# A change to a kernel

A Trainium2 kernel in raw Bass. Each change is traced through the code before it is run; then its result is given, and at the end why.

## The inputs

The reference program's inputs, by name, type and shape:

~~~text
L0_attn_x: float32 [4, 1024, 256]
L0_attn_Wq_down: float32 [256, 1024]
L0_attn_Wk_down: float32 [256, 1024]
L0_attn_Wv_down: float32 [256, 1024]
L0_attn_Wq_up_c: float32 [64, 8]
L0_attn_Wq_up_e: float32 [64, 8]
L0_attn_Wk_up_c: float32 [64, 8]
L0_attn_Wk_up_e: float32 [64, 8]
L0_attn_Wv_up: float32 [64, 16]
L0_attn_Wc: float32 [256, 256]
L0_ffn_router_w: float32 [8, 256]
L0_ffn_router_b: float32 [8]
L0_ffn_temperature: float32 [1]
L0_ffn_wg: float32 [8, 256, 512]
L0_ffn_wp: float32 [8, 256, 512]
L0_ffn_wo: float32 [8, 512, 256]
~~~

## The kernel

This version passes the check below. Parts that the changes do not touch are left out, as marked.

~~~python
import numpy as np
import concourse.bass as bass
from concourse import mybir
from contextlib import ExitStack
from collections import defaultdict
B, T, C, H, L, DH = 4, 1024, 256, 16, 64, 16
N = B * T
E, FF = 8, 512
NU = 16
GB = ((0, 1, 2), (3,))
GI = tuple(len(g) * T // 128 for g in GB)
HT = tuple(2 * n + E - 1 for n in GI)
HM = max(HT)
TILES = [(hf, i) for hf in range(2) for i in range(HT[hf])]
NT = len(TILES)
WSZ = 2 * FF * 2 + 4 * C
STEPS = [(q, kb) for q in range(2) for kb in range(4 * q + 4)]
ROWS = (0, 2, 4, 6, 1, 5, 3, 7)
BANKS = (([(7, 0, 512, 0)], 28, 1), ([(7, 512, 1024, 0)], 29, 1), ([(6, 0, 512, 0)], 15, 1),
         ([(4, 512, 640, 0), (6, 512, 896, 128)], 11, 4), ([(5, 0, 512, 0)], 23, 1),
         ([(1, 0, 256, 0), (5, 512, 768, 256)], 18, 4), ([(4, 0, 512, 0)], 8, 1), ([(3, 0, 512, 0)], 24, 1),
         ([(0, 0, 128, 0), (2, 0, 384, 128)], 3, 4))
MAXES = [(p, *bank) for p in range(2) for bank in BANKS]
EDGE = [n for n, (q, kb) in enumerate(STEPS) if kb >= 4 * q]
class Plan:
    def __init__(self):
        self.order, self.at, self.count = [], {}, defaultdict(int)
        self.bank, self.before, self.left, self.held, self.turn = {}, {}, [None] * 3, [False] * 3, 0
        self.score = {}
    def mark(self, sem, *key):
        self.count[sem] += 1
        self.at[key] = self.count[sem]
    def add(self, *item):
        self.order.append(item)
    def job(self, *key):
        while self.held[self.turn % 3]:
            self.turn += 1
        k = self.turn % 3
        self.turn += 1
        self.held[k] = True
        self.bank[key], self.before[key] = k, self.left[k]
        self.mark("pe_x", "x", *key)
    def sjob(self, *key):
        self.score[key] = len(self.score)
    def emptied(self, who, *key):
        k = self.bank[key]
        self.held[k], self.left[k] = False, (who, *key)
        self.mark("act_x" if who == "A" else "dve_x", "f", *key)
class Lane:
    def __init__(self, most=1000):
        self.items, self.most = [], most
    def add(self, key, gen, weight, begin, end):
        self.items.append([key, gen, weight, begin, end, 0.0])
    def upto(self, col):
        for _ in range(self.most):
            if not self.items:
                return
            it = self.items[0]
            if it[3] >= col or it[5] >= it[2] * (col - it[3]) / (it[4] - it[3]):
                return
            try:
                it[5] += next(it[1])
            except StopIteration:
                self.items.pop(0)
    def finish(self, key):
        while any(it[0] == key for it in self.items):
            try:
                next(self.items[0][1])
            except StopIteration:
                self.items.pop(0)
def plan():
    p = Plan()
    add, mark, job, emptied, sjob = p.add, p.mark, p.job, p.emptied, p.sjob
    def fold():
        for i in range(3):
            for a in range(2):
                add("fold", i, a)
                job("fold", i, a)
                emptied("A", "fold", i, a)
        for i in range(3):
            add("we", i)
            job("we", i)
            emptied("D", "we", i)
    def router_weights():
        add("rw")
        job("rw0")
        emptied("D", "rw0")
        job("rw1")
        emptied("A", "rw1")
        job("rw2")
        emptied("D", "rw2")
    def project(u):
        for ph in range(4):
            for ch in range(2):
                add("pj", u, ch, ph)
                if ph == 0:
                    sjob("pj", u, ch)
                    mark("pool_rope", "A", u, ch)
                elif ph == 2:
                    mark("pool_rope", "B", u, ch)
                    mark("pool_rope", "C", u, ch)
                elif ph == 3:
                    mark("act_part", "h", u, ch)
                    mark("pool_rope", "D", u, ch)
                yield 1
        add("pd", u)
    def values(b):
        for i in range(4):
            add("v", b, i)
            sjob("v", b, i)
            yield 1
    def maxima(u):
        for n in range(len(MAXES)):
            add("m", u, n)
            for a in range(2):
                job("m", u, n, a)
            for a in range(2):
                emptied("D", "m", u, n, a)
            yield 1
        add("mm", u)
        yield 0.5
        add("mt", u)
        job("mt", u)
        emptied("D", "mt", u)
        yield 0.6
    def rstd(key):
        mark("rs", "rs", *key)
        add("rs0", *key)
        yield 0.6
        add("rs1", *key)
    def batch_end(b):
        for i in range(5):
            if i < 4:
                add("et", b, i)
                if b < B - 1:
                    sjob("et", b, i)
                else:
                    job("et", b, i)
                    emptied("A", "et", b, i)
                yield 0.8
            if i == 0:
                continue
            for n in (2 * i - 2, 2 * i - 1):
                add("ep", b, n)
                job("ep", b, n)
                emptied("D", "ep", b, n)
                yield 1.0
        yield from rstd(("e", b, 8))
        add("en", b)
        yield 1.5
        add("el", b)
    def route(hf):
        for r in range(3):
            for part in "abcdefghi":
                add("r", hf, r, part)
                if part in "abgi":
                    mark("act_fn", "fn", hf, r, part)
                if part in "ab":
                    mark("dve_fn", "fv", hf, r, part)
                if part in "dfh":
                    job("r", hf, r, part)
                if part in "egi":
                    emptied("D", "r", hf, r, chr(ord(part) - 1))
                yield 1
        for part in "jklmnopq":
            add("r", hf, 3, part)
            if part == "j":
                mark("act_fn", "fn", hf, 3, part)
                mark("dve_fn", "fv", hf, 3, part)
            if part == "n":
                job("r", hf, 3, part)
            if part == "o":
                emptied("D", "r", hf, 3, "n")
            yield 1
        for i in range(8 * GB[hf][0], 8 * GB[hf][0] + GI[hf]):
            add("sc", hf, i)
            yield 1
    def clear_rows():
        for hf in range(2):
            for h in range(HT[hf]):
                add("z", hf, h)
                yield 1
    pending, late = [], []
    def values_product():
        u, n = late.pop(0)
        add("pv", u, n)
        q, kb = STEPS[n]
        if kb == 4 * q + 3:
            add("oc", u, q)
            pending.append((u, q))
    def attend(u, spread):
        cols = 0
        for n, (q, kb) in enumerate(STEPS):
            w = 512 - max(0, kb * 128 - q * 512)
            for pr in range(2):
                add("s", u, n, pr)
                sjob("s", u, n, pr)
                spread(cols + (0.35, 0.484)[pr] * w)
            turn_out()
            if len(late) == 2:
                values_product()
            cols += w
            late.append((u, n))
            spread(cols)
    def turn_out():
        while pending:
            u, q = pending.pop(0)
            add("ot", u, q)
            job("ot", u, q)
            emptied("D", "ot", u, q)
    def run(gen):
        for _ in gen:
            pass
    def after(gen):
        lanes[2].finish(("e", 2))
        lanes[4].finish(("z", 0))
        yield from gen
    U = 4608
    lanes = [Lane(1), Lane(), Lane(1), Lane(1), Lane()]
    lanes[4].add(("z", 0), clear_rows(), sum(HT), U * 1, U * 11)
    lanes[3].add(("r", 0), after(route(0)), 57, U * 13.07, U * 14.785)
    for u in range(NU):
        if u + 2 < NU:
            lanes[0].add(("p", u + 2), project(u + 2), 8, U * u - 1785 * (u > 0), U * u + 3214)
        if u + 1 < NU:
            lanes[1].add(("m", u + 1), maxima(u + 1), 19.1, U * u - 900 * (u > 0), U * (u + 1) - 900)
        if u % 4 == 2 and u // 4 + 1 < B:
            lanes[2].add(("v", u // 4 + 1), values(u // 4 + 1), 4, U * u, U * u + 4000)
        if u % 4 == 0 and u:
            lanes[2].add(("e", u // 4 - 1), batch_end(u // 4 - 1), 14, U * u + 1503, U * u + (2.0 if u < 12 else 0.674) * U)
    base = 0
    def spread(cols):
        for lane in lanes:
            lane.upto(base + cols)
    fold()
    run(project(0))
    router_weights()
    run(values(0))
    run(project(1))
    run(maxima(0))
    for u in range(NU):
        b = u // 4
        if u >= 14:
            add("fw", u)
        if u % 4 == 1 and b >= 1 and b + 1 < B:
            add("xt", b + 1)
        attend(u, spread)
        base += U
        if u == 13:
            lanes[4].finish(("z", 0))
            lanes[2].finish(("e", 2))
        lanes[0].finish(("p", u + 2))
        lanes[1].finish(("m", u + 1))
        if u % 4 == 3:
            lanes[2].finish(("v", b + 1))
    while late:
        values_product()
        turn_out()
    lanes[3].finish(("r", 0))
    add("moe")
    def combine(hf, groups):
        i0 = 8 * GB[hf][0]
        n1 = i0 + sum(groups)
        add("cw", hf)
        for n in range(i0, min(i0 + 3, n1)):
            add("cg", n)
            yield 1
        for size in groups:
            for i in range(size):
                if i0 + i + 3 < n1:
                    add("cg", i0 + i + 3)
                add("ca", hf, i0 + i, i)
                yield 1
            yield from rstd(("c", hf, size))
            for i in range(size):
                add("co", i0 + i, i)
                mark("act_co" if i % 2 else "dve_co", "co", i0 + i)
                if i % 4 == 3:
                    yield 1
            i0 += size
    def rest():
        yield from batch_end(B - 1)
        yield from route(1)
    early, late = rest(), combine(0, (24,))
    done = [0, 0]
    def other(j):
        if j < HT[0] + 2:
            if done[0] < 1.272 * j:
                done[0] += 1
                next(early, None)
            if j == HT[0] - 7:
                run(early)
        elif j >= HT[0] + 3:
            if done[1] < 1.051 * (j - HT[0] - 2.5):
                done[1] += 1
                next(late, None)
    def turn_x(j):
        add("tx", j)
        job("tx", j)
        emptied("D", "tx", j)
    def split(j, n):
        add("sp", j, n)
# ... lines 303 to 332 left out
    def __init__(self, e):
        self.e, self.past = e, {}
    def wait_ge(self, sem, value):
        if self.past.get(sem.name, 0) < value:
            self.past[sem.name] = value
            self.e.wait_ge(sem, value)
def program(nc, x, xT, wdT, wup_q, wup_k, wup_v, wc, cst, rope, rwT, rb, temp, wg, wp, wo, xs0, xs1, ys0, ys1, out):
    f32, f32r, bf, i32 = mybir.dt.float32, mybir.dt.float32r, mybir.dt.bfloat16, mybir.dt.int32
    ALU = mybir.AluOpType
    ACT = mybir.ActivationFunctionType
    AX = mybir.AxisListType.X
    NEG = -3.0e38
    xs, ys = (xs0, xs1), (ys0, ys1)
    pl_ = plan()
    order, at = pl_.order, pl_.at
    ctx = ExitStack()
    with ctx:
        def sb(name, shape, dt=f32, c=ctx):
            return c.enter_context(nc.sbuf_tensor(name, shape, dt))
        def sem(name):
            return ctx.enter_context(nc.semaphore(name))
        pe_x, pe_s, pe_pv, pe_up = (sem(n) for n in ("pe_x", "pe_s", "pe_pv", "pe_up"))
        act_x, act_s, act_o, act_part, act_fn, act_ln, act_w, act_relu, act_ca, act_co, act_xh = (
            sem("act_" + n) for n in ("x", "s", "o", "part", "fn", "ln", "w", "relu", "ca", "co", "xh"))
        dve_x, dve_mm, dve_init, dve_we, dve_c, dve_ve, dve_nm, dve_lg, dve_fn, dve_z2, dve_mask, dve_pos, dve_wgt, dve_eid, dve_co, dve_yg, dve_wl, dve_h = (
            sem("dve_" + n) for n in ("x", "mm", "init", "we", "c", "ve", "nm", "lg", "fn", "z2", "mask", "pos",
                                      "wgt", "eid", "co", "yg", "wl", "h"))
        pool_rope, pool_init, pool_nrm, pool_wl, pool_tri = (sem("pool_" + n) for n in ("rope", "init", "nrm", "wl", "tri"))
        d_cst, d_c, d_x, d_z, d_fw, d_o = (sem("d_" + n) for n in ("cst", "c", "x", "z", "fw", "o"))
        d_w, d_kq, d_m, d_g, d_one = ([sem(f"d_{n}{i}") for i in range(3)] for n in ("w", "kq", "m", "g", "one"))
        d_xt, d_sc, d_sw = ([sem(f"d_{n}{i}") for i in range(2)] for n in ("xt", "sc", "sw"))
        d_y = [[sem(f"d_y{hf}{i}") for i in range(2)] for hf in range(2)]
        d_cb = [sem(f"d_cb{i}") for i in range(4)]
        S = [ctx.enter_context(nc.psum_tensor(f"S{i}", [128, 2, 512], f32)) for i in range(2)]
        O = ctx.enter_context(nc.psum_tensor("O", [128, 512], f32))
        X = ctx.enter_context(nc.psum_tensor("X", [128, 3, 512], f32))
        CST = sb("CST", [128, 3, 128])
        ident, upper, ones = (CST[:, i, :] for i in range(3))
        x1 = sb("x1", [128, 32, 256])
        wgt = sb("wgt", [128, 2, 32])
        posi = sb("posi", [128, 2, 32], i32)
        lg = sb("lg", [128, 32, E])
        RBT = sb("RBT", [128, E + 2])
        RW = sb("RW", [128, 2, E])
        eidx = sb("eidx", [1, 2, HM], i32)
        rt = [sb(f"rt{i}", [128, 24, E]) for i in range(8)]
        rs = [sb(f"rs{i}", [128, 24]) for i in range(8)]
        re_ = [sb(f"re{i}", [128, 3 * E]) for i in range(8)]
        rei = sb("rei", [128, E], i32)
        IOT = sb("IOT", [128, HM])
# ... lines 383 to 386 left out
        REV = sb("REV", [128, E])
        st6 = sb("st6", [128, 2, 6])
        mv = sb("mv", [128, 24, 2])
        lnr = [sb(f"lnr{i}", [128, 24]) for i in range(4)]
        yn1 = sb("yn1", [128, 2048])
        WC = sb("WC", [128, 2, C + E])
        UP = sb("UP", [128, 3, 32])
        ot = sb("ot", [128, 512])
# ... lines 395 to 397 left out
        BM = sb("BM", [128, 4, 128], bf)
        mm_ = sb("mm", [128, 32])
# ... lines 400 to 403 left out
        def xt_(n):
            return sb(n, [128, 2, T], c=att)
        def kq_(n):
            return sb(n, [128, 2, 2, T], c=att)
# ... lines 408 to 412 left out
        RP = sb("RP", [128, 2, T], c=att)
        WE = sb("WE", [128, 2, 3 * C + E], c=att)
        tr, tq, t1 = (sb(n, [128, 2, 512], c=att) for n in ("tr", "tq", "t1"))
        ph, pl = (n[:, :, :].rearrange("p a t -> p (a t)") for n in (tr, t1))
# ... lines 417 to 420 left out
        with ExitStack() as before:
            FT, WCT = sb("FT", [128, 3, 2, C], c=before), sb("WCT", [128, 2, C], c=before)
        P = sb("P", [128, 2, 3, 2, 512], c=att)
        V1 = sb("V1", [128, 8, H, 17], c=att)
        XT, V, KQ, WD = [XT0, XT1], [V0, V1], [KQ0, KQ1, KQ2], [WD0, WD1, WD2]
        yn = [yn0, yn1[:, :].rearrange("p (i c) -> p i c", i=8)]
        att.close()
        W = sb("W", [128, E * WSZ])
        WH, WL = sb("WH", [128, 3, 2 * FF]), sb("WL", [128, 3, 2 * FF])
# ... lines 430 to 433 left out
        def bank(*key):
            return X[:, pl_.bank[key], :]
        def claim(q, *key):
            was = pl_.before[key]
            if was:
                q.wait_ge(act_x if was[0] == "A" else dve_x, at["f", *was[1:]])
            return bank(*key)
        def half(*key):
            return S[pl_.score[key] % 2]
        def claim_half(q, *key):
            k = pl_.score[key]
            if k >= 2:
                q.wait_ge(act_s, k - 1)
            return half(*key)
        def scored(*key):
            return pl_.score[key] + 1
        def width(n):
            q, kb = STEPS[n]
            off = max(0, kb * 128 - q * 512)
            return q, kb, off, 512 - off
        def bcast_e(v, n):
            return v.unsqueeze(2).to_broadcast([128, n, E])
        def route_views(hf):
            nb, ni, i0 = len(GB[hf]), GI[hf], 8 * GB[hf][0]
            l = lg[:, i0:i0 + ni, :]
            l4 = l.rearrange("p (b i) e -> p b i e", b=nb)
            R = [r[:, 0:ni, :] for r in rt]
            Q = [r[:, 0:ni] for r in rs]
            Z = [r[:, 0:E] for r in re_]
            Z2 = [r[:, 0:nb * E] for r in re_]
            return nb, ni, i0, l, l4, R, Q, Z, Z2
        def fetched(j):
            return d_g[j % 3], 16 * (j // 3 + 1)
        def wslot(j, n):
            return (2 * j + n) % 3
# ... lines 469 to 583 left out
        def _(e):
            q = Queue(e)
            q.wait_ge(d_cst, 32)
            for kind, *a in order:
# ... lines 588 to 603 left out
                elif kind == "rw":
                    b = claim(q, "rw0")
# ... lines 606 to 614 left out
                    b = claim(q, "rw2")
                    q.wait_ge(act_x, at["f", "rw1"])
                    q.wait_ge(dve_x, at["f", "rw0"])
                    for c in range(2):
                        for h in range(2):
                            t = e.matmul(b[:, c * E:c * E + E], WCT[:, h, c * 128:c * 128 + 128], WE[:, h, 768:776], start=h == 0, stop=h == 1)
                    t.then_inc(pe_x, 1)
                elif kind == "pj":
                    u, ch, phase = a
                    if phase:
# ... lines 625 to 627 left out
                    q.wait_ge(d_xt[n % 2], 16 * (n // 2 + 1))
                    q.wait_ge(dve_x, at["f", "we", 1])
                    for kt in range(2):
                        t = e.matmul(b[:, 0, :], WE[:, kt, g * 128:g * 128 + 128], XT[n % 2][:, kt, ch * 512:ch * 512 + 512],
                                     start=kt == 0, stop=kt == 1)
                    t.then_inc(pe_s, 1)
                elif kind == "v":
                    n, i = a
                    b = claim_half(q, "v", n, i)
                    q.wait_ge(d_xt[n % 2], 16 * (n // 2 + 1))
                    q.wait_ge(dve_x, at["f", "rw0"])
                    for h in range(2):
                        j = 256 * i + 128 * h
                        for kt in range(2):
                            t = e.matmul(b[:, h, 0:264], XT[n % 2][:, kt, j:j + 128], WE[:, kt, 512:776], start=kt == 0, stop=kt == 1)
                    t.then_inc(pe_s, 1)
# ... lines 644 to 664 left out
                elif kind == "s":
                    u, n, pr = a
                    s = u % 3
                    qh, kb, off, w = width(n)
# ... lines 669 to 672 left out
                    for h in range(2):
                        rows = slice(64 * h, 64 * h + 50)
                        t = e.matmul(b[:, h, 0:w], KQ[s][rows, 1, pr, kb * 128:kb * 128 + 128].bitcast(f32r),
                                     KQ[s][rows, 0, pr, qh * 512 + off:qh * 512 + 512].bitcast(f32r), start=True, stop=True)
                    t.then_inc(pe_s, 1)
                elif kind == "pv":
                    u, n = a
                    b, g, k = u // 4, u % 4, 12 * u + n
                    qh, kb, off, w = width(n)
                    q.wait_ge(act_s, scored("s", u, n, 1))
                    if n in EDGE:
                        q.wait_ge(pool_tri, 2 * (8 * u + EDGE.index(n) + 1))
                    q.wait_ge(act_s, scored("v", b, 3))
                    if kb == 0:
                        q.wait_ge(act_o, 2 * u + qh)
                    for j in range(4):
                        t = e.matmul(O[32 * j:32 * j + 17, off:512], V[b % 2][:, kb, g * 4 + j, :], P[:, j // 2, k % 3, j % 2, 0:w],
# ... lines 690 to 784 left out
        def _(e):
            q = Queue(e)
            e.preload_act_table_set("natural_log_exp_and_others")
            for kind, *a in order:
                if kind == "fold":
                    i, h = a
                    q.wait_ge(pe_x, at["x", "fold", i, h])
                    e.copy(FT[:, i, h, :], bank("fold", i, h)[:, 0:256]).then_inc(act_x, 1)
                elif kind == "rw":
                    q.wait_ge(pe_x, at["x", "rw1"])
                    e.copy(WCT[:, :, :], bank("rw1").rearrange("p (a c) -> p a c", a=2)).then_inc(act_x, 1)
                elif kind == "pj":
                    u, ch, phase = a
                    cs = slice(ch * 512, ch * 512 + 512)
                    if phase == 0:
                        q.wait_ge(pe_s, scored("pj", u, ch))
                        if u:
                            q.wait_ge(pool_rope, at["B", u - 1, ch])
                        e.copy(tq[:, ch, :], half("pj", u, ch)[:, 0, :]).then_inc(act_s, 1)
                    elif phase == 3:
                        q.wait_ge(pool_rope, at["C", u, ch])
                        e.copy(ph[:, cs].bitcast(f32r), t1[:, ch, :]).then_inc(act_part, 1)
                elif kind == "v":
                    b, i = a
                    b2 = half("v", b, i)
                    q.wait_ge(pe_s, scored("v", b, i))
                    q.wait_ge(dve_init, 2)
                    if b >= 2:
# ... lines 813 to 816 left out
                elif kind == "s":
                    u, n, pr = a
                    g = 12 * u + n
                    w = width(n)[3]
                    q.wait_ge(pe_s, scored("s", u, n, pr))
                    if g >= 3:
                        q.wait_ge(pe_pv, g - 2)
                    elif g == 0:
                        q.wait_ge(pe_x, at["x", "rw2"])
                    e.activation(P[:, pr, g % 3, :, 0:w], half("s", u, n, pr)[:, :, 0:w], ACT.Exp, scale=0.25).then_inc(act_s, 1)
                elif kind == "oc":
# ... lines 828 to 911 left out
        def _(e):
            q = Queue(e)
            chained = 0
            def link(t):
                nonlocal chained
                chained += 1
                t.then_inc(dve_c, 1)
            def linked():
                q.wait_ge(dve_c, chained)
            def red(out, in_, op):
                linked()
                link(e.tensor_reduce(out, in_, AX, op))
            def tt(out, in0, in1, op):
                linked()
                link(e.tensor_tensor(out, in0, in1, op))
            def ts(out, in0, s1, op0):
                linked()
                link(e.tensor_scalar(out, in0, s1, None, op0))
# ... lines 930 to 937 left out
            for kind, *a in order:
                if kind == "we":
# ... lines 940 to 942 left out
                    for ct in range(2):
# ... lines 944 to 948 left out
                        else:
                            t = e.tensor_copy(WE[:, ct, 512:768], src)
                    t.then_inc(dve_x, 1)
                elif kind == "rw":
                    q.wait_ge(pe_x, at["x", "rw0"])
                    for kt in range(2):
                        t = e.scalar_tensor_tensor(out=WE[:, kt, 768:776], in0=bank("rw0")[:, 0:E], scalar=-1.0 / C, in1=RW[:, kt, :],
                                                   op0=ALU.mult, op1=ALU.add)
                    t.then_inc(dve_x, 1)
                    q.wait_ge(pe_x, at["x", "rw2"])
                    e.tensor_copy(WC[:, :, C:C + E], bank("rw2")[:, 0:2 * E].rearrange("p (c e) -> p c e", c=2)).then_inc(dve_x, 1)
                    link(e.tensor_scalar(RBT[:, E:E + 1], RBT[:, E:E + 1], 0.1, None, ALU.max))
                    linked()
# ... lines 962 to 1060 left out
                    def over_i(z):
                        return z.unsqueeze(2).to_broadcast([128, nb, 8, E])
                    def first_best(gates, best, hot):
                        rev = REV[:, :].unsqueeze(1).to_broadcast([128, ni, E])
                        red(best, gates, ALU.max)
                        tt(hot, gates, bcast_e(best, ni), ALU.is_equal)
                        tt(R[4], hot, rev, ALU.mult)
                        red(Q[3], R[4], ALU.max)
                        tt(hot, R[4], bcast_e(Q[3], ni), ALU.is_equal)
# ... lines 1070 to 1210 left out
        def _(e):
# ... lines 1212 to 1214 left out
            e.iota(IOT[:, :], pattern=[[1, HM]], base=0, channel_multiplier=0, allow_small_or_imprecise_dtypes=True).then_inc(pool_init, 1)
            e.iota(REV[:, :], pattern=[[-1, E]], base=E, channel_multiplier=0, allow_small_or_imprecise_dtypes=True).then_inc(pool_init, 1)
            for kind, *a in order:
                if kind == "pj":
                    u, ch, phase = a
                    cs = slice(ch * 512, ch * 512 + 512)
                    if phase == 0:
                        q.wait_ge(act_s, scored("pj", u, ch))
                        q.wait_ge(d_c, 80)
                        if u:
                            q.wait_ge(d_kq[(u - 1) % 3], 192 * ((u - 1) // 3 + 1))
                        e.tensor_tensor(t1[:, ch, :], tq[:, ch, :], RP[:, 0, cs], ALU.mult).then_inc(pool_rope, 1)
                    elif phase == 2:
                        q.wait_ge(d_sw[ch], 128 * (u + 1))
# ... lines 1229 to 1234 left out
                elif kind == "s":
                    u, n, pr = a
                    if n in EDGE:
                        g = 12 * u + n
                        q.wait_ge(act_s, scored("s", u, n, pr))
                        e.affine_select(P[:, pr, g % 3, :, 0:128], P[:, pr, g % 3, :, 0:128], pattern=[[0, 2], [1, 128]],
                                        compare_op=ALU.is_ge, fill=zero, base=0, channel_multiplier=-1).then_inc(pool_tri, 1)
                elif kind == "en":
                    b, = a
                    q.wait_ge(dve_nm, b + 1)
                    for i in range(8):
                        z = x1[:, b * 8 + i, :]
                        e.tensor_scalar(z, z, lnr[1][:, i:i + 1], lnr[3][:, i:i + 1], ALU.mult, ALU.add).then_inc(pool_nrm, 1)
                elif kind == "sc":
                    hf, i = a
                    q.wait_ge(pool_nrm, 8 * (GB[hf][-1] + 1))
                    q.wait_ge(d_z, 16 * NT)
                    q.wait_ge(dve_pos, 2 * hf + 2)
# ... lines 1253 to 1282 left out
_OUT = ((B, T, C), "float32")
def kernel(**inputs):
# ... lines 1285 to 1302 left out
    rope = c(np.tile(np.repeat(rope[perm], 2, 0), (4, 1, 1)))
# ... lines 1304 to 1315 left out
    aps = {k: nc.dram_tensor(k, v.shape, f32, kind="ExternalInput").ap() for k, v in arrays.items()}
    for n in ("xs0", "xs1", "ys0", "ys1"):
        aps[n] = nc.dram_tensor(n, (HT[int(n[2])] * 128, C), f32, kind="Internal").ap()
    aps["out"] = nc.dram_tensor("out", (N, C), f32, kind="ExternalOutput").ap()
# ... lines 1320 to 1323 left out
~~~

## The check

Each version is built for the chip and then run in the instruction-level simulator with its race detector on. The run must end, and the outputs must be finite and agree with the reference within bounds. A version can fail by a data race, a semaphore race, a deadlock, NaN or inf, wrong values, a read of memory that it has not written, or a refusal by the build. The simulator fills memory that was never written with NaN and refuses most reads of bytes that still belong to an earlier tile. The race detector takes semaphore waits and drains, with what follows from them, as order. Queue order serves between TensorE's matmuls and transposes, except in the row-tile case below; on another engine it does not order a compute instruction's write after an earlier compute instruction's read, whatever the distance. It also counts as data races, when nothing orders them, two engines on one PSUM bank and 32-partition quadrant, reads included; two matmuls from different row tiles of one tiling mode into one bank and quadrant; and two Pool instructions in which different Q7 cores both read or both write the same 16 partitions, the cores being counted from each operand's start partition. A wait on an engine's compute instruction covers its earlier compute instructions. Most reads of SBUF or PSUM bytes last written under another tensor's name are refused, padding included.

## Change 1, to the kernel above

~~~diff
--- before.py
+++ after.py
@@ -22,6 +22,7 @@
          ([(0, 0, 128, 0), (2, 0, 384, 128)], 3, 4))
 MAXES = [(p, *bank) for p in range(2) for bank in BANKS]
 EDGE = [n for n, (q, kb) in enumerate(STEPS) if kb >= 4 * q]
+NEVER, LATE, U, AHEAD = 1 << 60, 200, 4608, 700
 class Plan:
     def __init__(self):
         self.order, self.at, self.count = [], {}, defaultdict(int)
@@ -46,28 +47,26 @@
         k = self.bank[key]
         self.held[k], self.left[k] = False, (who, *key)
         self.mark("act_x" if who == "A" else "dve_x", "f", *key)
-class Lane:
-    def __init__(self, most=1000):
-        self.items, self.most = [], most
-    def add(self, key, gen, weight, begin, end):
-        self.items.append([key, gen, weight, begin, end, 0.0])
-    def upto(self, col):
-        for _ in range(self.most):
-            if not self.items:
-                return
-            it = self.items[0]
-            if it[3] >= col or it[5] >= it[2] * (col - it[3]) / (it[4] - it[3]):
-                return
-            try:
-                it[5] += next(it[1])
-            except StopIteration:
-                self.items.pop(0)
-    def finish(self, key):
-        while any(it[0] == key for it in self.items):
-            try:
-                next(self.items[0][1])
-            except StopIteration:
-                self.items.pop(0)
+class Model:
+    def __init__(self):
+        self.now = dict(P=0, A=0, D=0, G=0)
+        self.end, self.s, self.x, self.open = {}, [], [], False
+    def run(self, engine, ready, took, *key):
+        self.now[engine] = max(self.now[engine], ready) + took
+        done = self.now[engine] + LATE
+        if key:
+            self.end[key] = done
+        return done
+    def of(self, *key):
+        return self.end.get(key, NEVER)
+    def half(self):
+        return NEVER if self.open else self.s[-2] if len(self.s) > 1 else 0
+    def banks(self, n=1):
+        k = len(self.x) + n - 4
+        return self.x[k] if k >= 0 else 0
+def width(n):
+    q, kb = STEPS[n]
+    return 512 - max(0, kb * 128 - q * 512)
 def plan():
     p = Plan()
     add, mark, job, emptied, sjob = p.add, p.mark, p.job, p.emptied, p.sjob
@@ -81,48 +80,99 @@
             add("we", i)
             job("we", i)
             emptied("D", "we", i)
+    t = Model()
+    def spaced(begin, end, n):
+        return [begin + (end - begin) * i / n for i in range(n)]
     def router_weights():
-        add("rw")
+        yield lambda: 0, -30000
+        add("rw", 0)
         job("rw0")
         emptied("D", "rw0")
         job("rw1")
         emptied("A", "rw1")
+        e = t.run("P", 0, 700)
+        t.x.append(t.run("D", e, 200, "rw0"))
+        t.x.append(t.run("A", e, 590, "rw1"))
+        yield lambda: t.of("rw1"), -20000
+        add("rw", 1)
         job("rw2")
         emptied("D", "rw2")
-    def project(u):
-        for ph in range(4):
+        t.x.append(t.run("D", t.run("P", 0, 500), 600))
+    def projections():
+        for u in range(NU):
+            when = spaced(U * (u - 2) - 2600, U * (u - 2) + 1600, 4) if u > 1 else spaced(-40000 + 20000 * u, -39000 + 20000 * u, 4)
             for ch in range(2):
-                add("pj", u, ch, ph)
-                if ph == 0:
-                    sjob("pj", u, ch)
+                for kt in range(2):
+                    yield (t.half, lambda: 0)[kt], when[2 * ch + kt]
+                    add("pj", u, ch, kt)
+                    e = t.run("P", (t.half, lambda: 0)[kt](), 860)
+                    t.open = not kt
+                    if kt == 0:
+                        sjob("pj", u, ch)
+                        continue
+                    a = t.run("A", e, 480)
+                    t.s.append(a)
                     mark("pool_rope", "A", u, ch)
-                elif ph == 2:
-                    mark("pool_rope", "B", u, ch)
-                    mark("pool_rope", "C", u, ch)
-                elif ph == 3:
-                    mark("act_part", "h", u, ch)
-                    mark("pool_rope", "D", u, ch)
-                yield 1
-        add("pd", u)
-    def values(b):
-        for i in range(4):
-            add("v", b, i)
-            sjob("v", b, i)
-            yield 1
-    def maxima(u):
-        for n in range(len(MAXES)):
-            add("m", u, n)
-            for a in range(2):
-                job("m", u, n, a)
-            for a in range(2):
-                emptied("D", "m", u, n, a)
-            yield 1
-        add("mm", u)
-        yield 0.5
-        add("mt", u)
-        job("mt", u)
-        emptied("D", "mt", u)
-        yield 0.6
+                    t.run("G", a, 1225)
+                    ropes.append((u, ch, 2, a + 2300))
+    def rotary():
+        while True:
+            if not ropes:
+                yield (lambda: ropes[0][3] if ropes else NEVER), 0
+                continue
+            u, ch, phase, ready = ropes[0]
+            yield lambda: ropes[0][3], -9000
+            ropes.pop(0)
+            add("pj", u, ch, phase)
+            if phase == 2:
+                mark("pool_rope", "B", u, ch)
+                mark("pool_rope", "C", u, ch)
+                t.run("G", ready, 1225)
+                ropes.append((u, ch, 3, t.run("G", 0, 1225)))
+                ropes.sort(key=lambda r: r[3])
+            else:
+                mark("act_part", "h", u, ch)
+                mark("pool_rope", "D", u, ch)
+                d = t.run("G", t.run("A", ready, 520), 1225)
+                parts[u] += 1
+                if parts[u] == 2:
+                    add("pd", u)
+                    t.end["kq", u] = max(d, t.of("s", u - 3) if u > 2 else 0) + 4500
+    def values():
+        for b in range(B):
+            when = spaced(U * (4 * b - 2), U * 4 * b - 1500, 8) if b else spaced(-25000, -24000, 8)
+            for i in range(4):
+                for h in range(2):
+                    yield (lambda: max(t.half(), t.of("rw0")), lambda: 0)[h], when[2 * i + h]
+                    add("v", b, i, h)
+                    e = t.run("P", 0 if h else t.half(), 880)
+                    t.open = not h
+                    if h:
+                        t.s.append(t.run("A", e, 680, "v", b))
+                    else:
+                        sjob("v", b, i)
+    def maxima():
+        for u in range(NU):
+            when = spaced(U * (u - 1) - 900, U * u - 1100, 20) if u else spaced(-10000, -9000, 20)
+            for n, (_, segments, _, _) in enumerate(MAXES):
+                yield lambda: max(t.of("kq", u), t.banks(2) - 250), when[n]
+                add("m", u, n)
+                edges = sum(k1 == (qb + 1) * 128 for qb, _, k1, _ in segments)
+                e = t.run("P", max(t.of("kq", u), t.banks(2) - 250), 300 + 110 * edges)
+                for a in range(2):
+                    job("m", u, n, a)
+                for a in range(2):
+                    emptied("D", "m", u, n, a)
+                    t.x.append(t.run("D", e, 600))
+            add("mm", u)
+            t.run("D", 0, 270, "mm", u)
+            yield lambda: max(t.of("mm", u), t.banks()), when[19]
+            add("mt", u)
+            job("mt", u)
+            emptied("D", "mt", u)
+            d = t.run("D", t.run("P", max(t.of("mm", u), t.banks()), 110), 400)
+            t.x.append(d)
+            t.end["m", u] = d + 2300
     def rstd(key):
         mark("rs", "rs", *key)
         add("rs0", *key)
@@ -146,9 +196,43 @@
                 emptied("D", "ep", b, n)
                 yield 1.0
         yield from rstd(("e", b, 8))
-        add("en", b)
-        yield 1.5
+        for i in range(8):
+            add("en", b, i)
+            yield 0.2
         add("el", b)
+    def batch_ends():
+        for b in range(B - 1):
+            when = spaced(U * (4 * b + 4) + 1500, U * (4 * b + 4) + (U * 2 if b < 2 else 3100), 22)
+            for i in range(5):
+                if i < 4:
+                    yield lambda: max(t.of("ot", 4 * b + 3, 1), t.half()), when[3 * i]
+                    add("et", b, i)
+                    sjob("et", b, i)
+                    a = t.run("A", t.run("P", t.half(), 440), 480, "et", b, i)
+                    t.s.append(a)
+                if i == 0:
+                    continue
+                for n in (2 * i - 2, 2 * i - 1):
+                    yield lambda: max(t.of("et", b, i - 1), t.banks()), when[3 * i - 2 + n % 2]
+                    add("ep", b, n)
+                    job("ep", b, n)
+                    emptied("D", "ep", b, n)
+                    t.x.append(t.run("D", t.run("P", t.banks(), 880), 550))
+                    t.run("D", 0, 500)
+            mark("rs", "rs", "e", b, 8)
+            yield lambda: t.now["P"] + 500, when[13]
+            add("rs0", "e", b, 8)
+            d = t.run("A", t.run("D", 0, 200), 400)
+            yield lambda: d, when[13]
+            add("rs1", "e", b, 8)
+            d = t.run("D", d, 1600)
+            for i in range(8):
+                yield lambda: d, when[14 + i]
+                add("en", b, i)
+                t.run("G", d, 560)
+            yield lambda: d, when[21]
+            add("el", b)
+            t.run("D", d, 600, "batch", b)
     def route(hf):
         for r in range(3):
             for part in "abcdefghi":
@@ -176,87 +260,86 @@
             add("sc", hf, i)
             yield 1
     def clear_rows():
-        for hf in range(2):
-            for h in range(HT[hf]):
-                add("z", hf, h)
-                yield 1
-    pending, late = [], []
-    def values_product():
-        u, n = late.pop(0)
-        add("pv", u, n)
-        q, kb = STEPS[n]
-        if kb == 4 * q + 3:
-            add("oc", u, q)
-            pending.append((u, q))
-    def attend(u, spread):
-        cols = 0
-        for n, (q, kb) in enumerate(STEPS):
-            w = 512 - max(0, kb * 128 - q * 512)
-            for pr in range(2):
-                add("s", u, n, pr)
-                sjob("s", u, n, pr)
-                spread(cols + (0.35, 0.484)[pr] * w)
-            turn_out()
-            if len(late) == 2:
-                values_product()
-            cols += w
-            late.append((u, n))
-            spread(cols)
-    def turn_out():
-        while pending:
-            u, q = pending.pop(0)
-            add("ot", u, q)
-            job("ot", u, q)
-            emptied("D", "ot", u, q)
+        rows = [(hf, h) for hf in range(2) for h in range(HT[hf])]
+        for (hf, h), when in zip(rows, spaced(U, U * 11, len(rows))):
+            yield lambda: 0, when
+            add("z", hf, h)
+        t.end["z",] = 0
+    def first_route():
+        when = spaced(U * 13.07, U * 14.785, 60)
+        at_ = 0
+        for i, _ in enumerate(route(0)):
+            yield lambda: max(at_, t.of("z"), t.of("batch", 2)), when[min(i, 59)]
+            at_ = t.now["P"] + 700
+    def scores():
+        for u in range(NU):
+            yield lambda: max(t.of("kq", u), t.of("m", u)), None
+            b = u // 4
+            if u >= 14:
+                add("fw", u)
+            if u % 4 == 1 and b >= 1 and b + 1 < B:
+                add("xt", b + 1)
+            for n in range(12):
+                w = width(n)
+                for pr in range(2):
+                    k = 12 * u + n
+                    yield lambda: max(t.half(), t.of("v", b), t.of("pv", k - 3) if k > 2 else 0), None
+                    add("s", u, n, pr)
+                    a = t.run("A", t.run("P", t.half(), 20 + w * 0.55, "s", u), 50 + w * 1.667, "e", k)
+                    sjob("s", u, n, pr)
+                    t.s.append(a)
+                    t.end["p", k] = t.run("G", a, 410) if n in EDGE else a
+                    t.cols += w / 2
+    def products():
+        for u in range(NU):
+            for n, (q, kb) in enumerate(STEPS):
+                k, g = 12 * u + n, 2 * u + q
+                yield lambda: max(t.of("p", k) if t.of("e", k) < NEVER and full(u, n) else NEVER,
+                                  t.of("oc", g - 1) if kb == 0 and g else 0,
+                                  t.of("ot", *divmod(g - 1, 2)) if kb == 4 * q + 3 and g else 0), -300
+                add("pv", u, n)
+                e = t.run("P", t.of("p", k), 60 + width(n) * 1.72, "pv", k)
+                if kb == 4 * q + 3:
+                    add("oc", u, q)
+                    t.run("A", e, 590, "oc", g)
+    def full(u, n):
+        return ("s", u, n, 1) in p.score
+    def outputs():
+        for u in range(NU):
+            for q in range(2):
+                yield lambda: max(t.of("oc", 2 * u + q), t.banks()), -500
+                add("ot", u, q)
+                job("ot", u, q)
+                emptied("D", "ot", u, q)
+                t.x.append(t.run("D", t.run("P", max(t.of("oc", 2 * u + q), t.banks()), 440), 750, "ot", u, q))
     def run(gen):
         for _ in gen:
             pass
-    def after(gen):
-        lanes[2].finish(("e", 2))
-        lanes[4].finish(("z", 0))
-        yield from gen
-    U = 4608
-    lanes = [Lane(1), Lane(), Lane(1), Lane(1), Lane()]
-    lanes[4].add(("z", 0), clear_rows(), sum(HT), U * 1, U * 11)
-    lanes[3].add(("r", 0), after(route(0)), 57, U * 13.07, U * 14.785)
-    for u in range(NU):
-        if u + 2 < NU:
-            lanes[0].add(("p", u + 2), project(u + 2), 8, U * u - 1785 * (u > 0), U * u + 3214)
-        if u + 1 < NU:
-            lanes[1].add(("m", u + 1), maxima(u + 1), 19.1, U * u - 900 * (u > 0), U * (u + 1) - 900)
-        if u % 4 == 2 and u // 4 + 1 < B:
-            lanes[2].add(("v", u // 4 + 1), values(u // 4 + 1), 4, U * u, U * u + 4000)
-        if u % 4 == 0 and u:
-            lanes[2].add(("e", u // 4 - 1), batch_end(u // 4 - 1), 14, U * u + 1503, U * u + (2.0 if u < 12 else 0.674) * U)
-    base = 0
-    def spread(cols):
-        for lane in lanes:
-            lane.upto(base + cols)
+    ropes, parts = [], defaultdict(int)
+    t.cols = 0
     fold()
-    run(project(0))
-    router_weights()
-    run(values(0))
-    run(project(1))
-    run(maxima(0))
-    for u in range(NU):
-        b = u // 4
-        if u >= 14:
-            add("fw", u)
-        if u % 4 == 1 and b >= 1 and b + 1 < B:
-            add("xt", b + 1)
-        attend(u, spread)
-        base += U
-        if u == 13:
-            lanes[4].finish(("z", 0))
-            lanes[2].finish(("e", 2))
-        lanes[0].finish(("p", u + 2))
-        lanes[1].finish(("m", u + 1))
-        if u % 4 == 3:
-            lanes[2].finish(("v", b + 1))
-    while late:
-        values_product()
-        turn_out()
-    lanes[3].finish(("r", 0))
+    streams = [[g, None] for g in (scores(), products(), outputs(), rotary(), projections(), maxima(), values(), batch_ends(),
+                                   router_weights(), clear_rows(), first_route())]
+    for stream in streams:
+        stream[1] = next(stream[0])
+    while True:
+        best = None
+        for i, (_, head) in enumerate(streams):
+            if head is None:
+                continue
+            ready, when = head[0](), head[1]
+            if ready >= NEVER:
+                continue
+            lag = 0 if when is None else -when if i in (1, 2, 3) else t.cols - when
+            soon = ready <= t.now["P"] + 40
+            rank = (lag >= -AHEAD, soon, lag if soon else -ready)
+            if best is None or rank > best[0]:
+                best = rank, i
+        if best is None:
+            break
+        i = best[1]
+        streams[i][1] = next(streams[i][0], None)
+    assert all(head is None for i, (_, head) in enumerate(streams) if i != 3)
     add("moe")
     def combine(hf, groups):
         i0 = 8 * GB[hf][0]
@@ -447,10 +530,8 @@
             return half(*key)
         def scored(*key):
             return pl_.score[key] + 1
-        def width(n):
-            q, kb = STEPS[n]
-            off = max(0, kb * 128 - q * 512)
-            return q, kb, off, 512 - off
+        def columns(n):
+            return *STEPS[n], 512 - width(n), width(n)
         def bcast_e(v, n):
             return v.unsqueeze(2).to_broadcast([128, n, E])
         def route_views(hf):
@@ -602,6 +683,15 @@
                                             FT[:, i, h, ct * 128:ct * 128 + 128], ident)
                     t.then_inc(pe_x, 1)
                 elif kind == "rw":
+                    if a[0]:
+                        b = claim(q, "rw2")
+                        q.wait_ge(act_x, at["f", "rw1"])
+                        q.wait_ge(dve_x, at["f", "rw0"])
+                        for c in range(2):
+                            for h in range(2):
+                                t = e.matmul(b[:, c * E:c * E + E], WCT[:, h, c * 128:c * 128 + 128], WE[:, h, 768:776], start=h == 0, stop=h == 1)
+                        t.then_inc(pe_x, 1)
+                        continue
                     b = claim(q, "rw0")
                     q.wait_ge(d_c, 80)
                     for kt in range(2):
@@ -612,35 +702,28 @@
                         for c in range(2):
                             t = e.transpose(b[:, h * 256 + c * 128:h * 256 + c * 128 + 128], WC[:, c, h * 128:h * 128 + 128], ident)
                     t.then_inc(pe_x, 1)
-                    b = claim(q, "rw2")
-                    q.wait_ge(act_x, at["f", "rw1"])
-                    q.wait_ge(dve_x, at["f", "rw0"])
-                    for c in range(2):
-                        for h in range(2):
-                            t = e.matmul(b[:, c * E:c * E + E], WCT[:, h, c * 128:c * 128 + 128], WE[:, h, 768:776], start=h == 0, stop=h == 1)
-                    t.then_inc(pe_x, 1)
                 elif kind == "pj":
-                    u, ch, phase = a
-                    if phase:
+                    u, ch, kt = a
+                    if kt > 1:
                         continue
                     n, g = u // 4, u % 4
                     b = claim_half(q, "pj", u, ch)
                     q.wait_ge(d_xt[n % 2], 16 * (n // 2 + 1))
                     q.wait_ge(dve_x, at["f", "we", 1])
-                    for kt in range(2):
-                        t = e.matmul(b[:, 0, :], WE[:, kt, g * 128:g * 128 + 128], XT[n % 2][:, kt, ch * 512:ch * 512 + 512],
-                                     start=kt == 0, stop=kt == 1)
-                    t.then_inc(pe_s, 1)
+                    t = e.matmul(b[:, 0, :], WE[:, kt, g * 128:g * 128 + 128], XT[n % 2][:, kt, ch * 512:ch * 512 + 512],
+                                 start=kt == 0, stop=kt == 1)
+                    if kt:
+                        t.then_inc(pe_s, 1)
                 elif kind == "v":
-                    n, i = a
+                    n, i, h = a
                     b = claim_half(q, "v", n, i)
                     q.wait_ge(d_xt[n % 2], 16 * (n // 2 + 1))
                     q.wait_ge(dve_x, at["f", "rw0"])
-                    for h in range(2):
-                        j = 256 * i + 128 * h
-                        for kt in range(2):
-                            t = e.matmul(b[:, h, 0:264], XT[n % 2][:, kt, j:j + 128], WE[:, kt, 512:776], start=kt == 0, stop=kt == 1)
-                    t.then_inc(pe_s, 1)
+                    j = 256 * i + 128 * h
+                    for kt in range(2):
+                        t = e.matmul(b[:, h, 0:264], XT[n % 2][:, kt, j:j + 128], WE[:, kt, 512:776], start=kt == 0, stop=kt == 1)
+                    if h:
+                        t.then_inc(pe_s, 1)
                 elif kind == "m":
                     u, n = a
                     p, segments, slot, many = MAXES[n]
@@ -665,7 +748,7 @@
                 elif kind == "s":
                     u, n, pr = a
                     s = u % 3
-                    qh, kb, off, w = width(n)
+                    qh, kb, off, w = columns(n)
                     b = claim_half(q, "s", u, n, pr)
                     q.wait_ge(d_kq[s], 192 * (u // 3 + 1))
                     q.wait_ge(d_m[s], 64 * (u // 3 + 1))
@@ -678,7 +761,7 @@
                 elif kind == "pv":
                     u, n = a
                     b, g, k = u // 4, u % 4, 12 * u + n
-                    qh, kb, off, w = width(n)
+                    qh, kb, off, w = columns(n)
                     q.wait_ge(act_s, scored("s", u, n, 1))
                     if n in EDGE:
                         q.wait_ge(pool_tri, 2 * (8 * u + EDGE.index(n) + 1))
@@ -790,13 +873,13 @@
                     i, h = a
                     q.wait_ge(pe_x, at["x", "fold", i, h])
                     e.copy(FT[:, i, h, :], bank("fold", i, h)[:, 0:256]).then_inc(act_x, 1)
-                elif kind == "rw":
+                elif kind == "rw" and a[0] == 0:
                     q.wait_ge(pe_x, at["x", "rw1"])
                     e.copy(WCT[:, :, :], bank("rw1").rearrange("p (a c) -> p a c", a=2)).then_inc(act_x, 1)
                 elif kind == "pj":
                     u, ch, phase = a
                     cs = slice(ch * 512, ch * 512 + 512)
-                    if phase == 0:
+                    if phase == 1:
                         q.wait_ge(pe_s, scored("pj", u, ch))
                         if u:
                             q.wait_ge(pool_rope, at["B", u - 1, ch])
@@ -805,7 +888,9 @@
                         q.wait_ge(pool_rope, at["C", u, ch])
                         e.copy(ph[:, cs].bitcast(f32r), t1[:, ch, :]).then_inc(act_part, 1)
                 elif kind == "v":
-                    b, i = a
+                    b, i, h = a
+                    if h == 0:
+                        continue
                     b2 = half("v", b, i)
                     q.wait_ge(pe_s, scored("v", b, i))
                     q.wait_ge(dve_init, 2)
@@ -817,7 +902,7 @@
                 elif kind == "s":
                     u, n, pr = a
                     g = 12 * u + n
-                    w = width(n)[3]
+                    w = width(n)
                     q.wait_ge(pe_s, scored("s", u, n, pr))
                     if g >= 3:
                         q.wait_ge(pe_pv, g - 2)
@@ -949,12 +1034,13 @@
                         else:
                             t = e.tensor_copy(WE[:, ct, 512:768], src)
                     t.then_inc(dve_x, 1)
-                elif kind == "rw":
+                elif kind == "rw" and a[0] == 0:
                     q.wait_ge(pe_x, at["x", "rw0"])
                     for kt in range(2):
                         t = e.scalar_tensor_tensor(out=WE[:, kt, 768:776], in0=bank("rw0")[:, 0:E], scalar=-1.0 / C, in1=RW[:, kt, :],
                                                    op0=ALU.mult, op1=ALU.add)
                     t.then_inc(dve_x, 1)
+                elif kind == "rw":
                     q.wait_ge(pe_x, at["x", "rw2"])
                     e.tensor_copy(WC[:, :, C:C + E], bank("rw2")[:, 0:2 * E].rearrange("p (c e) -> p c e", c=2)).then_inc(dve_x, 1)
                     link(e.tensor_scalar(RBT[:, E:E + 1], RBT[:, E:E + 1], 0.1, None, ALU.max))
@@ -1218,7 +1304,7 @@
                 if kind == "pj":
                     u, ch, phase = a
                     cs = slice(ch * 512, ch * 512 + 512)
-                    if phase == 0:
+                    if phase == 1:
                         q.wait_ge(act_s, scored("pj", u, ch))
                         q.wait_ge(d_c, 80)
                         if u:
@@ -1240,11 +1326,10 @@
                         e.affine_select(P[:, pr, g % 3, :, 0:128], P[:, pr, g % 3, :, 0:128], pattern=[[0, 2], [1, 128]],
                                         compare_op=ALU.is_ge, fill=zero, base=0, channel_multiplier=-1).then_inc(pool_tri, 1)
                 elif kind == "en":
-                    b, = a
+                    b, i = a
                     q.wait_ge(dve_nm, b + 1)
-                    for i in range(8):
-                        z = x1[:, b * 8 + i, :]
-                        e.tensor_scalar(z, z, lnr[1][:, i:i + 1], lnr[3][:, i:i + 1], ALU.mult, ALU.add).then_inc(pool_nrm, 1)
+                    z = x1[:, b * 8 + i, :]
+                    e.tensor_scalar(z, z, lnr[1][:, i:i + 1], lnr[3][:, i:i + 1], ALU.mult, ALU.add).then_inc(pool_nrm, 1)
                 elif kind == "sc":
                     hf, i = a
                     q.wait_ge(pool_nrm, 8 * (GB[hf][-1] + 1))
~~~

### Trace

1. The diff in order.
   - Constants `NEVER, LATE, U, AHEAD` are added.
   - `Lane` is replaced by `Model`, a time estimator used only by the plan. `width(n)` moves to module level, and the old form becomes `columns(n)`.
   - `rw` splits into `("rw", 0)` (banks rw0, rw1) and `("rw", 1)` (rw2), with semaphores `act_x`, `dve_x` and `pe_x`.
   - `pj` now has phases 0 and 1 (the two matmuls), 2 and 3 (rotary). Mark "A" moves to phase 1. It touches S halves, `pe_s`, `act_s` and `pool_rope`.
   - `v` splits by h. `m`, `mt`, `ot`, `et`, `ep`, `s` and `pv` become streams. `en` splits into eight items.
   - `clear_rows` and route 0 become streams. The lanes become a loop that picks the best-ranked stream.
   - The engine bodies follow the new item shapes.

2. `rw`. TensorE in `("rw", 1)` claims rw2 and waits on `at["f", "rw1"]` and `at["f", "rw0"]`. Both are marked in `("rw", 0)`, which one generator emits first. VectorE's rw2 part moves to the second item and ScalarE keeps rw1 in the first. The waits go with their instructions, so this closes.

3. Open S halves. Could another job take a half between the two matmuls of `pj`? `sjob` is called at kt 0, and `t.open = not kt` makes `half()` return `NEVER`. Heads of `scores`, `values`, `batch_ends` and `projections` kt 0 all include `half`. The second item has ready 0, and `pe_s` and `act_s` each rise once, at the second item. `v` does the same with `open = not h`. The numbering of scores therefore matches the order of increments.

4. The second matmul with `start=False` may have other TensorE work before it, in X or O. Those are other banks, and the `has_written` bits are per bank and quadrant as the Trainium skill's PSUM page says, so the open group survives.

5. `en`: eight items each wait `dve_nm >= b + 1`, and `pool_nrm` still gains 8 per batch. In the batch-end stream, `rs0`, `rs1`, then `en` come in order. This closes. The final `batch_end` also yields eight items with `add("en", b, i)`, matching `b, i = a`.

6. Cross-engine order of rotary work. ScalarE at phase 1 has `if u: q.wait_ge(pool_rope, at["B", u - 1, ch])` before the copy into `tq` that increments `act_s`. GpSimd at phase 1 has `q.wait_ge(act_s, scored("pj", u, ch))` and then, for u > 0, `q.wait_ge(d_kq[(u - 1) % 3], 192 * ((u - 1) // 3 + 1))`. Both engines walk `order` in sequence. Previously `run(project(0))` emitted every phase of unit 0 before unit 1. Question: does the new loop still place phase 2 of (0, ch) before phase 1 of (1, ch)?

7. The projection head's readiness is `t.half` or 0, with nothing about ropes, so only ranks can give that order. Rank is `(lag >= -AHEAD, soon, lag if soon else -ready)`. Before any score, `t.cols` is 0, so a projection's lag is `-when`: 40000, 39750, 39500, 39250 for unit 0 and 20000, 19750, 19500, 19250 for unit 1. Rotary is stream 3: its first head has when 0, lag 0, and its later head has when -9000, lag 9000.

8. First trips by hand.
   - pj(0,0,0): P = 860.
   - pj(0,0,1): P = 1720, e = 1920, A = 2400, a = 2600. `s` = [2600], G = 3825, rope (0,0,2) ready 4900.
   - pj(0,1,0): one entry in `s`, so `half()` is 0 and it is soon; P = 2580.
   - pj(0,1,1): P = 3440, e = 3640, A = 4120, a = 4320. `s` = [2600, 4320], rope (0,1,2) ready 6620.
   Each of these lags exceeds router lag 30000, so they come first.

9. Next, `("rw", 0)` has lag 30000 against the projection's 20000. P = 4140, e = 4340. rw0 ends at 4540 + 200 = 4740; rw1 ends at 4930 + 200 = 5130.

10. Next choice, with the soon limit 4180:
   - router ready 5130, no;
   - values ready max(2600, 4740) = 4740, no;
   - rotary ready 4900, no;
   - scores, products, outputs, maxima, batch ends and route are at `NEVER`;
   - `clear_rows` has lag -4608, below -700.
   The projection (1,0,0) has `half()` = `s[-2]` = 2600 and is soon. It is emitted and P = 5000, with `open` true.

11. Next choice, with limit 5040: router 5130, no; values `NEVER` because of `open`; rotary 4900 is soon with lag 0; projection (1,0,1) has ready 0 and lag 19750. The projection wins. Had rotary shown its second head, 9000 would still lose. So `("pj", 1, 0, 1)` precedes `("pj", 0, 0, 2)` in `order`.

12. Semaphore values. Marks on `pool_rope` so far: A(0,0) = 1, A(0,1) = 2, A(1,0) = 3. B(0,0) is marked only when rotary runs, so `at["B", 0, 0]` is at least 4. ScalarE reaches pj(1,0,1) and waits for `pool_rope >= 4` or more. GpSimd has made two increments and stands at its own pj(1,0,1), waiting for `act_s >= 3`. `scored("pj", 1, 0)` is 3, since scores 0 and 1 are unit 0's. Only ScalarE's blocked copy makes the third `act_s` increment. Each waits on the other.

13. Does any line break the cycle? `Queue.past` drops only waits already satisfied by an equal or larger earlier value; on this item neither is. The GpSimd wait also requires `d_kq[0] >= 192`. The pd lines are left out, but `add("pd", u)` comes only after both phase 3 items, which stand later in `order`. The `act_s`/`pool_rope` cycle needs no unseen line.

14. Could the plan itself fail before that? Keys match: `("kq", u)`, `("m", u)`, `("oc", g)`, `("ot", u, q)`, `("z",)`, `("batch", 2)`. Streams with low lag are still chosen when nothing better is ready, and rotary is exempt from the final assertion. No stall appears. For middle units such as u = 6 the phases start 4608 columns apart, with ropes ready 2300 after the copy, so the fault sits in the first units, beginning with the unit 0 to 1 start. The last unit adds no new dependency.

15. Ranking: the wait cycle between ScalarE and GpSimd at `("pj", 1, 0, 1)` is fixed by the plan's arithmetic and occurs on every schedule, near the start. No race was found ahead of it. The forecast is that the kernel hangs with ScalarE waiting on `pool_rope` and GpSimd on `act_s`.

Verdict before the run: it deadlocks (chance of passing: 4 in 100).

### Result

The version read memory that it had not written, or went out of bounds.

~~~text
RuntimeError: Attempt to read data for sbuf tensor lg (id: 10) accessed memory that's uninitialized
~~~

## Trying a fix

Steps 11 and 12 hold: ScalarE and GpSimd block at `("pj", 1, 0, 1)`. `lg` likely gets its values from ScalarE's `v` items, which stand behind that copy, so a read finds none; its reader is left out. `pd` of the previous unit must precede the next projection.

~~~diff
--- before.py
+++ after.py
@@ -104,5 +104,5 @@
             for ch in range(2):
                 for kt in range(2):
-                    yield (t.half, lambda: 0)[kt], when[2 * ch + kt]
+                    yield (lambda: NEVER if u and parts[u - 1] < 2 else t.half(), lambda: 0)[kt], when[2 * ch + kt]
                     add("pj", u, ch, kt)
                     e = t.run("P", (t.half, lambda: 0)[kt](), 860)
~~~

With `parts[u - 1] < 2` giving `NEVER`, both halves of unit u - 1 pass phase 3 and `pd` before unit u opens a half. ScalarE's wait on B and GpSimd's wait on `d_kq` then look only backwards. Rotary heads stay finite while ropes are pending, so the plan cannot stall on the gate. The risk is that `lg` is read too early by a left-out branch that the new item shapes upset, a separate fault this order would not cure. Chance of passing: 57 in 100.

The patched version read memory that it had not written, or went out of bounds.

~~~text
RuntimeError: Attempt to read data for sbuf tensor lg (id: 10) accessed memory that's uninitialized
~~~

### A second try, on top of the first

The unchanged message shows that the first patch removed an order cycle, yet its account of `lg` was wrong. `first_route` runs `for i, _ in enumerate(route(0))`, and that loop advances `route(0)` before its own `yield`. The call `stream[1] = next(stream[0])` before the main loop therefore executes `add("r", 0, 0, "a")` right after `fold()`, ahead of every projection and every `v` item. The readiness test on `t.of("z")` and `t.of("batch", 2)` guards only part b onwards. The left-out code of part a likely reads `lg` at once; `route_views` views its 24 tiles, none written so early. The old `after` finished its two lanes first. Each step must run after its yield. `route(0)` has 27 + 8 + 24 = 59 steps, so 60 turns with `next(steps, None)` complete it. `clear_rows` already yields first.

~~~diff
--- before.py
+++ after.py
@@ -268,7 +268,8 @@
     def first_route():
         when = spaced(U * 13.07, U * 14.785, 60)
-        at_ = 0
-        for i, _ in enumerate(route(0)):
+        at_, steps = 0, route(0)
+        for i in range(60):
             yield lambda: max(at_, t.of("z"), t.of("batch", 2)), when[min(i, 59)]
+            next(steps, None)
             at_ = t.now["P"] + 700
     def scores():
~~~

Part a now enters `order` only after `el` of batch 2 and the last `z`, so every logit that the first route views has been produced. The 60 turns cover 59 steps, and the spare one adds nothing. The new risk is a second fault that the early read hid: each route step moves one turn later among the `m` jobs, and left-out handlers of `pj`, `rw` or `et` may depend on the old order. That keeps the odds moderate. Chance of passing: 66 in 100.

The patched version passed the check.

The pass confirms that the route's early first item caused the read; the patched version was not run on a chip. "The unchanged message shows that the first patch removed an order cycle" is false: it shows only that the cycle did not cause the read. The first try guessed at left-out lines for `lg`, and the second took it from left-out lines that part a reads `lg`. The patch cures both orders and keeps the streams, giving up projection matmuls ahead of the previous unit's `pd`. The run with that gate alone stopped at the read of `lg`, so it did not test the gate, and the route change alone was not run.

## Why change 1 failed

The deciding rule, that bytes may not be read before they are written, comes from the check. A Python generator runs up to its first `yield` on the first `next`, so a gate holds only what stands after its `yield`. Before the change no lane was advanced at creation, and `after` finished `("e", 2)` and `("z", 0)` before `yield from gen`. By the code a chip would be harmed too: routing would start from stale SBUF bytes (not run).

The trace in hindsight. Step 10 put route at `NEVER`, which is true of the head's readiness; the mistake was to take that as meaning that nothing had been emitted before the gate. Step 14 listed keys and never ran the setup call `next(stream[0])`. Running each generator to its first `yield` shows that `first_route` is the only one that adds an item there. Step 4 reaches a true conclusion by a loose statement: the clearing by a group's first matmul goes by bank and quadrant, while the bits themselves go by quadrant and fp32 column.

The cycle in steps 8 to 13 recounts correctly: P = 5000 after the `kt` 0 matmul of unit 1, `act_s` needed at 3, `pool_rope` at 4 or more. It is a second real fault of the failing version, though no run shows it as a hang. The patched version lacks it, since `parts[u - 1] < 2` holds unit u back until `add("pd", u - 1)` stands in `order`.

Step 15 ranked that hang first, but the early route item stands in `order` ahead of every `pj`, and an illegal read stops the simulator at once.

To carry over. When a schedule is rebuilt from Python generators that are primed with `next`, list what each one emits before its first `yield`, and check that any item meant to be gated stands after the `yield` carrying the gate.
